# A change to a kernel

A Trainium2 kernel in raw Bass. Each change is traced through the code before it is run; then its result is given, and at the end why.

## The inputs

From the reference program:

~~~python
kernel_name = 'mk_macaron_d1_jaxref_r2_a7ff87'
~~~

The reference program's inputs, by name, type and shape:

~~~text
L0_attn_x: float32 [1, 4096, 1024]
L0_attn_W_in: float32 [2048, 1024]
L0_attn_conv_w: float32 [1024, 4]
L0_attn_conv_b: float32 [1024]
L0_attn_W_xproj: float32 [96, 1024]
L0_attn_W_dt: float32 [1024, 64]
L0_attn_b_dt: float32 [1024]
L0_attn_A_log: float32 [1024, 16]
L0_attn_Dskip: float32 [1024]
L0_attn_W_out: float32 [1024, 1024]
L0_ffn_weight: float32 [1024, 1024]
L0_ffn_bias: float32 [1024]
~~~

## The kernel

This version passes the check below. Parts that the changes do not touch are left out, as marked.

~~~python
from contextlib import ExitStack
import concourse.bass as bass
from concourse import mybir
ALU = mybir.AluOpType
ACT = mybir.ActivationFunctionType
AX_X = mybir.AxisListType.X
F32 = mybir.dt.float32
F16 = mybir.dt.float16
I32 = mybir.dt.int32
RADD = bass.bass_isa.ReduceOp.add
RABSMAX = bass.bass_isa.ReduceOp.absmax
P = 128
L, D = 4096, 1024
NS = 16
R = 64
G = D // P
# ... lines 17 to 19 left out
TT1 = T1 // P
# ... lines 21 to 30 left out
def wait(eng, sem, count):
    if isinstance(count, int) and count <= 0:
        return
    eng.wait_ge(sem, count)
# ... lines 35 to 38 left out
def prepare_weights(nc, sem, w_ffn, w_in, w_out, tern, wu, consts, ident, split_dram):
# ... lines 40 to 43 left out
    with ExitStack() as ctx:
# ... lines 45 to 52 left out
        part_done, total_done, small = sem("w_part_done"), sem("w_total_done"), sem("w_small")
        factor_done, hi_done, lo_done = sem("w_factor_done"), sem("w_hi_done"), sem("w_lo_done")
        tern_step, parts_stored, ident_step = sem("tern_step"), sem("w_parts_stored"), sem("ident_step")
        with nc.Block() as block:
# ... lines 57 to 91 left out
            def _(dve):
                steps = [0]
                def link(ins):
                    steps[0] += 1
                    ins.then_inc(small, 1)
                    dve.wait_ge(small, steps[0])
# ... lines 98 to 145 left out
def row_stats(dve, nc, row, stats, mv, vn, idle, chain, ready, read, k):
    for h in range(2):
        ins = nc.vector.bn_stats(stats[:, 6 * h:6 * h + 6], row[:, h * HALF:(h + 1) * HALF])
    ins.then_inc(chain, 1)
    wait(dve, chain, k * 2 + 1)
    nc.vector.memset(idle, 0.0)
    nc.vector.bn_aggr(mv[:, 0:2], stats[:, 0:12]).then_inc(chain, 1)
    wait(dve, chain, k * 2 + 2)
    wait(dve, read, k)
    nc.vector.tensor_scalar(vn[:, 0:1], mv[:, 1:2], EPS, 1.0 / (XS * XS), ALU.add, ALU.mult)
    nc.vector.tensor_scalar(vn[:, 1:2], mv[:, 0:1], -1.0, None, ALU.mult).then_inc(ready, 1)
def row_scale(pool, nc, vn, minus_half, sn, ready, chain, done, used, k):
    wait(pool, ready, k + 1)
    wait(pool, used, k)
    nc.gpsimd.tensor_tensor(sn[:, 0:1], vn[:, 0:1], minus_half, ALU.pow).then_inc(chain, 1)
    wait(pool, chain, k + 1)
    nc.gpsimd.tensor_tensor(sn[:, 1:2], vn[:, 1:2], sn[:, 0:1], ALU.mult).then_inc(done, 1)
def first_pass(nc, sem, ins, tern, wu, consts, ident, dram):
    with ExitStack() as ctx:
# ... lines 165 to 173 left out
        xin = [sb(f"xin{i}", [P, D]) for i in range(2)]
        x1 = [sb(f"x1_{i}", [P, D]) for i in range(2)]
        xn = [sb(f"xn{i}", [P, D]) for i in range(2)]
        xt = sb("xt", [P, 2, G, P], F16)
        xz = [sb(f"xz{i}", [P, 2, 2, G, T2], F16) for i in range(2)]
        up = [sb(f"up{i}", [P, T1 + 3]) for i in range(2)]
        acc = [sb(f"acc{i}", [P, T1]) for i in range(2)]
        halo = sb("halo", [P, G, 3])
        u = [sb(f"u{i}", [P, G, T1]) for i in range(2)]
        ud = [sb(f"ud{i}", [P, T1]) for i in range(2)]
        y0 = [sb(f"y0_{i}", [P, TT1, 2 * P]) for i in range(2)]
        xdbl = sb("xdbl", [R + 2 * NS, T1])
        ct = sb("ct", [P, TT1, NS])
        rel = [sb(f"rel{i}", [P, T1]) for i in range(2)]
        ex = [sb(f"ex{i}", [P, T1]) for i in range(2)]
        lg = [sb(f"lg{i}", [P, T1]) for i in range(2)]
        res = sb("res", [P, T1])
        dt = [sb(f"dt{i}", [P, T1]) for i in range(2)]
        dtu = [sb(f"dtu{i}", [P, T1]) for i in range(2)]
        small = sb("small1", [P, 64])
        stats = [small[:, 0:12], small[:, 12:24]]
        mv = [small[:, 24:26], small[:, 26:28]]
        vn = [small[:, 28:30], small[:, 30:32]]
        sn = [small[:, 32:34], small[:, 34:36]]
        minus_half = consts["minus_half"]
        def bank(name, shape=(P, HALF)):
            return ctx.enter_context(nc.psum_tensor(name, list(shape), F32))
        p_tr = [bank(f"p_tr{i}") for i in range(2)]
        p_ffn = [bank(f"p_ffn{i}") for i in range(2)]
        p_u = [bank(f"p_u{i}") for i in range(2)]
        p_s = [bank(f"p_s{i}") for i in range(2)]
        const_loaded, const_done = sem("const_loaded1"), sem("const_done1")
        x_loaded = [sem(f"x_loaded{i}") for i in range(2)]
        xb_done, x1_done = sem("xb_done"), sem("x1_done")
        x1_stored = [sem(f"x1_stored{i}") for i in range(2)]
        ln_chain = [sem(f"ln{i}_chain") for i in range(2)]
        stats_ready = [sem(f"stats{i}_ready") for i in range(2)]
        pow_done = [sem(f"pow{i}_done") for i in range(2)]
        scale_ready = [sem(f"scale{i}_ready") for i in range(2)]
        xn_done = [sem(f"xn{i}_done") for i in range(2)]
        tr_full = [sem(f"tr_full{i}") for i in range(2)]
        hi_done = [sem(f"hi_done{i}") for i in range(2)]
        tr_split = [sem(f"tr_split{i}") for i in range(2)]
        ffn_full = sem("ffn_full")
        xz_stored = [sem(f"xz_stored{i}") for i in range(2)]
        u_full, up_done, conv_chain, conv_done = sem("u_full"), sem("up_done"), sem("conv_chain"), sem("conv_done")
        silu_done = sem("silu_done")
        s_full = [sem(f"s_full{i}") for i in range(2)]
        s_free = [sem(f"s_free{i}") for i in range(2)]
        ud_done, y0_stored = sem("ud_done"), [sem(f"y0_stored{i}") for i in range(2)]
        b_stored, ct_stored = sem("b_stored"), sem("ct_stored")
# ... lines 225 to 233 stand in the diff
        def s_units(j, phase, kinds="xycd"):
            before = sum(per_phase[j][:phase]) + sum(sum(n) for n in per_phase[:j])
            return [(v, *units[v]) for v in range(before, before + per_phase[j][phase]) if units[v][0] in kinds]
        def s_units_before(j, phase):
            if phase:
                return s_units(j, phase - 1, "d")
            return s_units(j - 1, 3, "d") if j else []
        def unit_at(d, kind, g):
            v = units.index((kind, g))
            return v % 2, d * NU + v // 2 + 1
        def had_u(i, j):
            before = i if j else i - 1
            return not isinstance(i, int) or 0 <= before < C1
        def drive(eng, step, prologue=None):
            if prologue:
                prologue()
            for j in range(TT1):
                step(-1, 1, j, True, False, False)
            for j in range(TT1):
                step(0, 0, j, True, True, False)
            for j in range(TT1):
                step(1, 1, j, True, True, True)
            with eng.Fori(0, (C1 - 4) // 2) as turn:
                for o in range(2):
                    for j in range(TT1):
                        step(turn * 2 + 2 + o, o, j, True, True, True)
            for j in range(TT1):
                step(C1 - 2, C1 % 2, j, True, True, True)
            for j in range(TT1):
                step(C1 - 1, (C1 - 1) % 2, j, False, True, True)
            for j in range(TT1):
                step(C1, C1 % 2, j, False, False, True)
        with nc.Block() as block:
            @block.sync
            def _(sp):
                loads = [(wx[:], ins["W_xproj"].rearrange("(g p) m -> p g m", p=P)), (wdt[:], ins["W_dt"]),
                         (half_bias[:], ins["bias"].partition_broadcast(P)),
                         (conv_w[:], ins["conv_w"].rearrange("(g p) k -> p g k", p=P)),
                         (conv_b[:], ins["conv_b"].rearrange("(g p) -> p g", p=P)),
                         (dt_b[:], ins["b_dt"].rearrange("(g p) -> p g", p=P)),
                         (dskip[:], ins["Dskip"].rearrange("(g p) -> p g", p=P))]
                def load_x(k, b, row):
                    wait_alone(sp, xn_done[0], k - 1)
                    wait_alone(sp, xb_done, k - 1)
                    sp.dma_start(xin[b][:], ins["x"][bass.ds(row, P), :]).then_inc(x_loaded[b], 16)
                load_x(0, 0, 0)
                load_x(1, 1, P)
                with nc.allow_non_contiguous_dma(reason="small constants"):
                    for dst, src in loads:
                        sp.dma_start(dst, src).then_inc(const_loaded, 16)
                def s_stores(d, j, phase):
                    for v, kind, g in s_units(j, phase, "xcy") + s_units_before(j, phase):
                        if kind == "x":
                            wait_alone(sp, s_free[v % 2], d * NU + v // 2 + 1)
                            sp.dma_start(dram["b"][bass.ds(d * 2, 2)].rearrange("h n t -> n h t"),
                                         xdbl[R:R + NS, :].rearrange("n (h t) -> n h t", h=2)).then_inc(b_stored, 16)
                        if kind == "c":
                            wait_alone(sp, s_free[v % 2], d * NU + v // 2 + 1)
# ... lines 292 to 294 left out
                        if kind == "y" and g % 2:
                            wait_alone(sp, s_free[v % 2], d * NU + v // 2 + 1)
# ... lines 297 to 305 left out
                def step(i, par, j, f_on, u_on, s_on):
                    f, k = i + 1, (i + 1) * TT1 + j
                    if s_on:
                        s_stores(i - 1, j, 0)
                        s_stores(i - 1, j, 1)
                    if f_on:
                        wait_alone(sp, x1_done, k * 2 + 2)
                        sp.dma_start(dram["x1"][bass.ds(k * P, P), :], x1[j % 2][:]).then_inc(x1_stored[j % 2], 16)
                        if not last(k + 1):
                            load_x(k + 2, j % 2, k * P + 2 * P)
                    if s_on:
                        s_stores(i - 1, j, 2)
                        s_stores(i - 1, j, 3)
                    if f_on and j == TT1 - 1:
                        for b in range(2):
                            wait_alone(sp, tr_split[b], k * 2 + 2)
# ... lines 322 to 334 left out
            def _(pool):
                def prologue():
                    row_scale(pool, nc, vn[0], minus_half, sn[0], stats_ready[0], pow_done[0], scale_ready[0],
                              xn_done[0], 0)
                def s_work(d, dpar, j, phase):
                    for v, kind, g in s_units_before(j, phase):
                        q = d * G + g
                        wait(pool, dt_done, q + 1)
                        wait(pool, dt_stored[g % 2], (d * (G // 2) + g // 2) * 32)
                        nc.gpsimd.tensor_tensor(dtu[g % 2][:], dt[g % 2][:], u[dpar][:, g, :], ALU.mult).then_inc(dtu_done, 1)
                def step(i, par, j, f_on, u_on, s_on):
                    k = (i + 1) * TT1 + j
                    if f_on:
                        wait(pool, x_loaded[j % 2], ((i + 1) * 2 + j // 2 + 1) * 16)
# ... lines 349 to 352 left out
                        nc.gpsimd.tensor_tensor(x1[j % 2][:], xin[j % 2][:], half_bias[:], ALU.add).then_inc(xb_done, 1)
                    if s_on:
                        s_work(i - 1, 1 - par, j, 0)
                        s_work(i - 1, 1 - par, j, 1)
                    if f_on:
                        if not last(k):
                            row_scale(pool, nc, vn[0], minus_half, sn[0], stats_ready[0], pow_done[0],
                                      scale_ready[0], xn_done[0], k + 1)
                        row_scale(pool, nc, vn[1], minus_half, sn[1], stats_ready[1], pow_done[1],
                                  scale_ready[1], xn_done[1], k)
                    if s_on:
                        s_work(i - 1, 1 - par, j, 2)
                        s_work(i - 1, 1 - par, j, 3)
                drive(pool, step, prologue)
            @block.scalar
            def _(act):
                def normalise(n, src, k):
                    wait(act, scale_ready[n], k + 1)
                    wait(act, tr_full[1], k * 2 - 1 + n)
                    nc.scalar.activation(xn[n][:], src, ACT.Identity, bias=sn[n][:, 1:2],
                                         scale=sn[n][:, 0:1]).then_inc(xn_done[n], 1)
                def high(n, k, dst, b):
                    wait(act, tr_full[b], k * 2 + n + 1)
                    nc.scalar.activation(dst, p_tr[b][:].rearrange("p (g t) -> p g t", g=4), ACT.Copy).then_inc(hi_done[b], 1)
                def u_work(i, g):
                    q = i * G + g
                    wait(act, u_full, q + 1)
                    wait(act, conv_done, q - 1)
                    nc.scalar.activation(up[g % 2][:, 3:3 + T1], p_u[g % 2][:], ACT.Copy,
                                         scale=consts["u_scale"]).then_inc(up_done, 1)
                def silu(i, par, g):
                    q = i * G + g
                    wait(act, conv_done, q + 1)
                    if g == 0:
                        wait(act, dtu_done, (i - 1) * G)
                        wait(act, ud_done, (i - 1) * G)
                    nc.scalar.activation(u[par][:, g, :], acc[g % 2][:], ACT.Silu).then_inc(silu_done, 1)
                def s_work(d, j, phase):
                    for v, kind, g in s_units(j, phase, "xd"):
                        if kind == "x":
                            wait(act, s_full[v % 2], d * NU + v // 2 + 1)
                            wait(act, b_stored, d * 16)
                            b, m = unit_at(d - 1, "d", G - 1)
                            wait(act, s_full[b], m)
                            nc.scalar.activation(xdbl[:], p_s[v % 2][0:R + 2 * NS, :], ACT.Copy).then_inc(s_free[v % 2], 1)
                        if kind == "d":
                            q = d * G + g
                            wait(act, s_full[v % 2], d * NU + v // 2 + 1)
                            wait(act, dt_done, q - 1)
                            nc.scalar.activation(rel[g % 2][:], p_s[v % 2][:], ACT.Relu, bias=dt_b[:, g:g + 1])
                            nc.scalar.activation(ex[g % 2][:], p_s[v % 2][:], ACT.Abs, bias=dt_b[:, g:g + 1]
                                                 ).then_inc(s_free[v % 2], 1)
                            wait(act, s_free[v % 2], d * NU + v // 2 + 1)
                            nc.scalar.activation(ex[g % 2][:], ex[g % 2][:], ACT.Exp, scale=-1.0).then_inc(exp_done, 1)
                            wait(act, exp_done, q + 1)
                            nc.scalar.activation(lg[g % 2][:], ex[g % 2][:], ACT.Ln, bias=1.0).then_inc(ln_done, 1)
                def prologue():
                    act.wait_ge(x_loaded[0], 16)
                    act.wait_ge(const_loaded, 16 * 7)
                    nc.scalar.mul(half_bias[:], half_bias[:], 0.5).then_inc(const_done, 1)
                    normalise(0, xin[0][:], 0)
# ... lines 414 to 441 stand in the diff
                            wait(act, xz_stored[1 - par], (f - (1 - par)) * 16)
                        for b in range(2):
# ... lines 444 to 449 stand in the diff
                def low(n, k, src_hi, dst, b):
                    wait(dve, hi_done[b], k * 2 + n + 1)
                    nc.vector.tensor_tensor(dst, p_tr[b][:].rearrange("p (g t) -> p g t", g=4), src_hi,
                                            ALU.subtract).then_inc(tr_split[b], 1)
                def conv(i, g):
                    q = i * G + g
                    src, dst = up[g % 2], acc[g % 2]
                    nc.vector.tensor_copy(src[:, 0:3], halo[:, g, :]).then_inc(conv_chain, 1)
                    wait(dve, conv_chain, q * 4 + 1)
                    wait(dve, up_done, q + 1)
                    wait(dve, silu_done, q - 1)
                    nc.vector.tensor_scalar(dst[:], src[:, 0:T1], conv_w[:, g, 0:1], conv_b[:, g:g + 1],
                                            ALU.mult, ALU.add).then_inc(conv_chain, 1)
                    for tap in (1, 2):
                        wait(dve, conv_chain, q * 4 + 1 + tap)
                        nc.vector.scalar_tensor_tensor(out=dst[:], in0=src[:, tap:tap + T1], scalar=conv_w[:, g, tap:tap + 1],
                                                       in1=dst[:], op0=ALU.mult, op1=ALU.add).then_inc(conv_chain, 1)
                    nc.vector.tensor_copy(halo[:, g, :], src[:, T1:T1 + 3])
                    wait(dve, conv_chain, q * 4 + 4)
                    nc.vector.scalar_tensor_tensor(out=dst[:], in0=src[:, 3:3 + T1], scalar=conv_w[:, g, 3:4],
                                                   in1=dst[:], op0=ALU.mult, op1=ALU.add).then_inc(conv_done, 1)
                def s_work(d, dpar, j, phase):
                    for v, kind, g in s_units(j, phase, "cy") + s_units_before(j, phase):
                        q = d * G + g
                        if kind == "c":
                            wait(dve, s_full[v % 2], d * NU + v // 2 + 1)
                            wait(dve, ct_stored, d * 16)
                            nc.vector.tensor_copy(ct[:], p_s[v % 2][:, 0:TT1 * P].rearrange(
                                "p (t n) -> p t n", t=TT1)[:, :, R + NS:R + 2 * NS]).then_inc(s_free[v % 2], 1)
                        if kind == "y":
                            wait(dve, s_full[v % 2], d * NU + v // 2 + 1)
                            wait(dve, y0_stored[g // 2 % 2], (d * 2 + g // 4) * 16)
                            nc.vector.tensor_copy(y0[g // 2 % 2][:, :, (g % 2) * P:(g % 2 + 1) * P],
                                                  p_s[v % 2][:].rearrange("p (t n) -> p t n", t=TT1)).then_inc(s_free[v % 2], 1)
                            if g + 2 < G:
                                times_dskip(d, dpar, g + 2)
                        if kind == "d":
                            wait(dve, dt_done, q)
                            wait(dve, exp_done, q + 1)
                            nc.vector.tensor_scalar(res[:], ex[g % 2][:], 1.0, -1.0, ALU.add, ALU.add).then_inc(sp_chain, 1)
                            wait(dve, sp_chain, q * 3 + 1)
                            nc.vector.tensor_tensor(res[:], ex[g % 2][:], res[:], ALU.subtract).then_inc(sp_chain, 1)
                            wait(dve, ln_done, q + 1)
                            wait(dve, sp_chain, q * 3 + 2)
                            nc.vector.tensor_tensor(res[:], lg[g % 2][:], res[:], ALU.add).then_inc(sp_chain, 1)
                            wait(dve, sp_chain, q * 3 + 3)
                            wait(dve, dtu_done, q - 1)
                            wait(dve, dt_stored[g % 2], (d * (G // 2) + g // 2) * 32)
                            nc.vector.tensor_tensor(dt[g % 2][:], res[:], rel[g % 2][:], ALU.add).then_inc(dt_done, 1)
                def times_dskip(d, dpar, g):
                    b, m = unit_at(d, "y", g - 2) if g >= 2 else unit_at(d - 1, "y", g + 6)
                    wait(dve, s_full[b], m)
                    wait(dve, silu_done, d * G + g + 1)
                    nc.vector.tensor_scalar(ud[g % 2][:], u[dpar][:, g, :], dskip[:, g:g + 1], None,
                                            ALU.mult).then_inc(ud_done, 1)
                def prologue():
                    nc.vector.memset(halo[:], 0.0)
                    dve.wait_ge(x_loaded[0], 16)
                    row_stats(dve, nc, xin[0], stats[0], mv[0], vn[0], small[:, 40:41], ln_chain[0], stats_ready[0], scale_ready[0], 0)
                    dve.wait_ge(const_loaded, 16 * 7)
# ... lines 510 to 532 stand in the diff
                            nc.vector.scalar_tensor_tensor(out=x1[j % 2][:, h * HALF:(h + 1) * HALF], in0=p_ffn[h][:],
                                                           scalar=consts["ffn_scale"],
                                                           in1=x1[j % 2][:, h * HALF:(h + 1) * HALF],
                                                           op0=ALU.mult, op1=ALU.add).then_inc(x1_done, 1)
                        wait(dve, x1_done, k * 2 + 2)
                        row_stats(dve, nc, x1[j % 2], stats[1], mv[1], vn[1], small[:, 41:42], ln_chain[1], stats_ready[1],
                                  scale_ready[1], k)
                    if s_on:
                        s_work(d, 1 - par, j, 2)
                    if f_on:
# ... lines 543 to 552 stand in the diff
                def turn(n, k):
                    wait(pe, xn_done[n], k + 1)
                    for b in range(2):
                        wait(pe, tr_split[b], k * 2 + n)
                        for q in range(4):
                            g = 4 * b + q
# ... lines 559 to 569 stand in the diff
                        mm.then_inc(ffn_full, 1)
                def u_product(i, par, g):
                    wait(pe, up_done, i * G + g - 1)
                    n = 0
                    for kk in range(G):
                        for wa, xa in ((0, 0), (0, 1), (1, 0)):
                            mm = nc.tensor.matmul(p_u[g % 2][:].rearrange("p (h t) -> p h t", h=2),
                                                  wu[wa][:, kk, g * P:(g + 1) * P], xz[par][:, xa, :, kk, :],
                                                  start=(n == 0), stop=(n == 3 * G - 1))
                            n += 1
                    mm.then_inc(u_full, 1)
                def s_work(d, dpar, j, phase):
                    for v, kind, g in s_units(j, phase):
                        wait(pe, s_free[v % 2], d * NU + v // 2)
                        ps = p_s[v % 2]
                        if kind == "x":
                            wait(pe, silu_done, d * G + G)
                            for q in range(G):
                                mm = nc.tensor.matmul(ps[0:R + 2 * NS, :], wx[:, q, :], u[dpar][:, q, :],
                                                      start=(q == 0), stop=(q == G - 1))
                        if kind == "y":
                            wait(pe, ud_done, d * G + g + 1)
                            for t in range(TT1):
                                mm = nc.tensor.transpose(ps[:, t * P:(t + 1) * P], ud[g % 2][:, t * P:(t + 1) * P], ident[:])
                        if kind == "c":
                            wait(pe, s_free[x_bank], d * NU + 1)
                            for t in range(TT1):
                                mm = nc.tensor.transpose(ps[:, t * P:t * P + R + 2 * NS], xdbl[:, t * P:(t + 1) * P],
                                                         ident[0:R + 2 * NS, 0:R + 2 * NS])
                        if kind == "d":
                            wait(pe, s_free[x_bank], d * NU + 1)
                            mm = nc.tensor.matmul(ps[:], wdt[:, g * P:(g + 1) * P], xdbl[0:R, :], start=True, stop=True)
                        mm.then_inc(s_full[v % 2], 1)
                x_bank = unit_at(0, "x", 0)[0]
                def prologue():
                    pe.wait_ge(const_loaded, 16 * 7)
                def step(i, par, j, f_on, u_on, s_on):
                    k = (i + 1) * TT1 + j
                    if s_on:
# ... lines 609 to 631 stand in the diff
        def sb(name, shape, dt=F32):
            return ctx.enter_context(nc.sbuf_tensor(name, shape, dt))
        wz = sb("wz", [P, 2, G, D], F16)
        wo = sb("wo", [P, 2, G, D], F16)
        half_bias = sb("half_bias2", [P, D])
        neg_a = sb("neg_a", [P, G, NS])
        carry = sb("carry", [P, NS, G])
        dt = [sb(f"dt_{i}", [P, G, T2]) for i in range(2)]
        dtu = [sb(f"dtu_{i}", [P, G, T2]) for i in range(2)]
        ct = [sb(f"ct_{i}", [P, TT2, NS]) for i in range(2)]
        NB = 2
        bb = [sb(f"bb{i}", [P, NB, T2]) for i in range(2)]
        dbu = [sb(f"dbu{i}", [P, G // 2, T2]) for i in range(4)]
        h = [sb(f"h{i}", [P, G, T2]) for i in range(2)]
        y = [[sb(f"y{i}{t}", [P, D]) for t in range(TT2)] for i in range(2)]
        xz = sb("xz_2", [P, 2, G, T2], F16)
        x1 = [sb(f"x1_2{t}", [P, D]) for t in range(TT2)]
        q = [sb(f"q{i}", [P, HALF]) for i in range(2 * TT2)]
        tokt = sb("tokt", [P, 2, G, P], F16)
        xn = sb("xn_2", [P, D])
        o = [sb(f"o{i}", [P, HALF]) for i in range(2)]
        small = sb("small2", [P, 48])
        stats, mv, vn, sn = small[:, 0:12], small[:, 12:14], small[:, 14:16], small[:, 16:18]
        gs = [small[:, 20 + 8 * t:28 + 8 * t] for t in range(TT2)]
        def banks(name, n, shape=(P, HALF)):
            return [ctx.enter_context(nc.psum_tensor(f"{name}{i}", list(shape), F32)) for i in range(n)]
        p_da = banks("p_da", 2)
        p_ht = banks("p_ht", TT2, (P, D))
        p_g = banks("p_g", 2)
        const_loaded, w_loaded, a_done, bias_done = (sem(n) for n in ("const_loaded2", "w2_loaded", "a_done", "bias2_done"))
        carry_set = sem("carry_set")
        dt_loaded = [sem(f"dt2_loaded{i}") for i in range(2)]
        y_loaded = [sem(f"y2_loaded{i}") for i in range(2)]
        b_loaded = [sem(f"b2_loaded{i}") for i in range(2)]
        xz_loaded = sem("xz2_loaded")
        x1_loaded = [sem(f"x1_2_loaded{t}") for t in range(TT2)]
        da_done, dbu_done, scan_done, carry_done = (sem(n) for n in ("da_done", "dbu_done", "scan_done", "carry_done"))
        ht_full = [sem(f"ht_full{t}") for t in range(TT2)]
        y_added = [sem(f"y_added{t}") for t in range(TT2)]
        g_full = [sem(f"g_full{i}") for i in range(2)]
        g_free = [sem(f"g_free{i}") for i in range(2)]
        th_done, gate_done = sem("th_done"), sem("gate_done")
        tok_chain, tok_scale, y_scaled, hi_done = (sem(n) for n in ("tok_chain", "tok_scale", "y_scaled", "hi2_done"))
        ln_chain, stats_ready, pow_done, scale_ready, xn_done = (
            sem(n) for n in ("ln2_chain", "stats2_ready", "pow2_done", "scale2_ready", "xn2_done"))
        xb_done, fin_done = sem("xb2_done"), sem("fin_done")
        o_stored = [sem(f"o_stored{i}") for i in range(2)]
        FFN = {0: [("f", 1, 0)], 1: [("f", 1, 1)]}
        OUT = {4: [("t", 0, 0), ("t", 0, 1)], 5: [("o", 0, 0)], 6: [("o", 0, 1)], 7: [("t", 1, 0), ("t", 1, 1)],
# ... lines 681 to 701 left out
        def drive(eng, body, prologue):
# ... lines 703 to 705 left out
            with eng.Fori(0, (C2 - 4) // 2) as turn:
                body(turn * 2 + 2, 0)
                body(turn * 2 + 3, 1)
            for i in range(C2 - 2, C2 + 2):
                body(i, i % 2)
        with nc.Block() as block:
            @block.sync
            def _(sp):
# ... lines 714 to 742 left out
                def load_x1(c, t):
                    wait_alone(sp, fin_done, ((c - 1) * TT2 + t + 1) * 2)
                    sp.dma_start(x1[t][:], dram["x1"][bass.ds(c * T2 + t * P, P), :]).then_inc(x1_loaded[t], 16)
# ... lines 746 to 783 left out
            def _(pool):
# ... lines 785 to 807 left out
                def add_bias(c, t):
                    wait(pool, xn_done, c * TT2 + t + 1)
                    nc.gpsimd.tensor_tensor(x1[t][:], x1[t][:], half_bias[:], ALU.add).then_inc(xb_done, 1)
                def finish(i, c, t, x):
# ... lines 812 to 814 left out
                    nc.gpsimd.tensor_tensor(o[x][:], o[x][:], x1[t][:, x * HALF:(x + 1) * HALF], ALU.add).then_inc(fin_done, 1)
                def body(i, par):
                    e_on, c_on, z_on = flags(i)
                    for n in range(NS):
# ... lines 819 to 831 left out
                        if c_on:
                            if n in (2, 3):
                                gate(i - 1, 1 - par, n - 2)
                            if n in (9, 14):
                                row_scale(pool, nc, vn, consts["minus_half"], sn, stats_ready, pow_done, scale_ready,
# ... lines 837 to 845 left out
            def _(act):
# ... lines 847 to 882 left out
                def normalise(i, c, t):
                    wait(act, scale_ready, c * TT2 + t + 1)
                    if not (isinstance(i, int) and i == 1 and t == 0):
                        b, m = place(i if t else i - 1, "n", 1 - t, 1)
                        wait(act, g_full[b], m + 1)
                    nc.scalar.activation(xn[:], x1[t][:], ACT.Identity, bias=sn[:, 1:2], scale=sn[:, 0:1]).then_inc(xn_done, 1)
                def body(i, par):
                    e_on, c_on, z_on = flags(i)
                    c = i - 1
                    for n in range(NS):
# ... lines 893 to 902 left out
                        if c_on:
# ... lines 904 to 907 left out
                            if n == 9:
                                normalise(i, c, 0)
                            if n in (12, 15):
                                high(i, "n", n // 15)
                            if n == 14:
                                normalise(i, c, 1)
                drive(act, body, prologue)
            @block.vector
            def _(dve):
# ... lines 917 to 944 left out
                def low(i, kind, t):
                    before = {("t", 0): 0, ("t", 1): 2, ("n", 0): 4, ("n", 1): 6}[kind, t]
                    for x in range(2):
                        b, m = place(i, kind, t, x)
                        wait(dve, hi_done, (i - 1) * 8 + before + x + 1)
                        nc.vector.tensor_tensor(tokt[:, 1, 4 * x:4 * x + 4, :], p_g[b][:].rearrange("p (g t) -> p g t", g=4),
                                                tokt[:, 0, 4 * x:4 * x + 4, :], ALU.subtract).then_inc(g_free[b], 1)
                def add_product(i, t, x):
# ... lines 953 to 957 left out
                    half = x1[t][:, x * HALF:(x + 1) * HALF]
# ... lines 959 to 975 left out
                def body(i, par):
                    e_on, c_on, z_on = flags(i)
                    for n in range(NS):
# ... lines 979 to 989 left out
                        if c_on:
# ... lines 991 to 994 left out
                            if n in (7, 12):
# ... lines 996 to 999 left out
                                row_stats(dve, nc, x1[t], stats, mv, vn, small[:, 40:41], ln_chain, stats_ready,
                                          scale_ready, (i - 1) * TT2 + t)
# ... lines 1002 to 1069 left out
def macaron_block(nc, ins, out):
    dram = {
        "x1": nc.dram_tensor("x1_scratch", [L, D], F32, kind="Internal").ap(),
        "xz": nc.dram_tensor("xz_scratch", [C2, 2, P, G * T2], F16, kind="Internal").ap(),
        "y0": nc.dram_tensor("y0_scratch", [L, D], F32, kind="Internal").ap(),
        "dt": nc.dram_tensor("dt_scratch", [C2, P, G, T2], F32, kind="Internal").ap(),
        "dtu": nc.dram_tensor("dtu_scratch", [C2, P, G, T2], F32, kind="Internal").ap(),
        "b": nc.dram_tensor("b_scratch", [C2, NS, T2], F32, kind="Internal").ap(),
        "ct": nc.dram_tensor("ct_scratch", [L, NS], F32, kind="Internal").ap(),
# ... lines 1079 to 1109 left out
~~~

## The check

Each version is built for the chip and then run in the instruction-level simulator with its race detector on. The run must end, and the outputs must be finite and agree with the reference within bounds. A version can fail by a data race, a semaphore race, a deadlock, NaN or inf, wrong values, a read of memory that it has not written, or a refusal by the build. The simulator fills memory that was never written with NaN and refuses most reads of bytes that still belong to an earlier tile.

## Change 1, to the kernel above

~~~diff
--- before.py
+++ after.py
@@ -225,9 +225,9 @@
         abs_done, exp_done, ln_done = sem("abs_done"), sem("exp_done"), sem("ln_done")
         sp_chain, dt_done, dtu_done = sem("softplus_chain"), sem("dt_done"), sem("dtu_done")
         dt_stored = [sem(f"dt_stored{i}") for i in range(2)]
-        units = [("y", 0), ("x", 0), ("y", 1), ("c", 0), ("y", 2), ("d", 0), ("y", 3), ("d", 1), ("d", 2), ("y", 4),
-                 ("d", 3), ("d", 4), ("y", 5), ("d", 5), ("d", 6), ("y", 6), ("d", 7), ("y", 7)]
-        per_phase = [(1, 1, 1, 2), (1, 1, 1, 1), (1, 1, 1, 1), (1, 2, 1, 1)]
+        units = [("y", 0), ("y", 1), ("x", 0), ("c", 0), ("d", 0), ("y", 2), ("d", 1), ("d", 2), ("y", 3), ("d", 3),
+                 ("y", 4), ("d", 4), ("y", 5), ("d", 5), ("d", 6), ("y", 6), ("d", 7), ("y", 7)]
+        per_phase = [(1, 1, 1, 1), (1, 1, 1, 2), (1, 1, 1, 1), (1, 2, 1, 1)]
         NU = len(units) // 2
         def last(k):
             return isinstance(k, int) and k + 1 >= L // P
@@ -414,28 +414,26 @@
                 def step(i, par, j, f_on, u_on, s_on):
                     f = i + 1
                     k = f * TT1 + j
+                    before = (i if j else i - 1, (2 * j - 1) % G)
+                    if had_u(i, j):
+                        u_work(*before)
                     if f_on:
                         wait(act, ffn_full, k * 2)
                         for b in range(2):
                             high(0, k, xt[:, 0, 4 * b:4 * b + 4, :], b)
+                    if s_on:
+                        s_work(i - 1, j, 0)
+                        s_work(i - 1, j, 1)
+                    if f_on and not last(k):
+                        normalise(0, xin[(j + 1) % 2][:], k + 1)
                     if had_u(i, j):
-                        silu(i if j else i - 1, par if j else 1 - par, (2 * j - 1) % G)
-                    if s_on:
-                        s_work(i - 1, j, 0)
+                        silu(before[0], par if j else 1 - par, before[1])
+                    if s_on:
+                        s_work(i - 1, j, 2)
+                    if f_on:
+                        normalise(1, x1[j % 2][:], k)
                     if u_on:
                         u_work(i, 2 * j)
-                    if f_on and not last(k):
-                        normalise(0, xin[(j + 1) % 2][:], k + 1)
-                    if s_on:
-                        s_work(i - 1, j, 1)
-                    if u_on:
-                        silu(i, par, 2 * j)
-                    if f_on:
-                        normalise(1, x1[j % 2][:], k)
-                    if s_on:
-                        s_work(i - 1, j, 2)
-                    if u_on:
-                        u_work(i, 2 * j + 1)
                     if f_on:
                         if j == 0:
                             wait(act, u_full, (f - 1) * G)
@@ -444,6 +442,8 @@
                             high(1, k, xz[1 - par][:, 0, j // 2, 4 * b:4 * b + 4, (j % 2) * P:(j % 2 + 1) * P], b)
                     if s_on:
                         s_work(i - 1, j, 3)
+                    if u_on:
+                        silu(i, par, 2 * j)
                 drive(act, step, prologue)
             @block.vector
             def _(dve):
@@ -510,23 +510,19 @@
                 def step(i, par, j, f_on, u_on, s_on):
                     f, d = i + 1, i - 1
                     k = f * TT1 + j
-                    if s_on and j == 0:
-                        times_dskip(d, 1 - par, 0)
-                        times_dskip(d, 1 - par, 1)
                     if f_on:
                         for b in range(2):
                             low(0, k, xt[:, 0, 4 * b:4 * b + 4, :], xt[:, 1, 4 * b:4 * b + 4, :], b)
+                    if had_u(i, j):
+                        conv(i if j else i - 1, (2 * j - 1) % G)
                     if s_on:
                         s_work(d, 1 - par, j, 0)
-                    if f_on and not last(k):
-                        wait(dve, x_loaded[(j + 1) % 2], (f * 2 + (j + 1) // 2 + 1) * 16)
-                        row_stats(dve, nc, xin[(j + 1) % 2], stats[0], mv[0], vn[0], small[:, 40:41], ln_chain[0],
-                                  stats_ready[0], scale_ready[0], k + 1)
-                    if u_on:
-                        conv(i, 2 * j)
-                    if s_on:
                         s_work(d, 1 - par, j, 1)
                     if f_on:
+                        if not last(k):
+                            wait(dve, x_loaded[(j + 1) % 2], (f * 2 + (j + 1) // 2 + 1) * 16)
+                            row_stats(dve, nc, xin[(j + 1) % 2], stats[0], mv[0], vn[0], small[:, 40:41], ln_chain[0],
+                                      stats_ready[0], scale_ready[0], k + 1)
                         wait(dve, xb_done, k + 1)
                         for h in range(2):
                             wait(dve, ffn_full, k * 2 + h + 1)
@@ -543,10 +539,13 @@
                         for b in range(2):
                             hi, lo = (xz[1 - par][:, a, j // 2, 4 * b:4 * b + 4, (j % 2) * P:(j % 2 + 1) * P] for a in range(2))
                             low(1, k, hi, lo, b)
+                    if u_on:
+                        conv(i, 2 * j)
                     if s_on:
                         s_work(d, 1 - par, j, 3)
-                    if u_on:
-                        conv(i, 2 * j + 1)
+                    if u_on and j == TT1 - 1:
+                        times_dskip(i, par, 0)
+                        times_dskip(i, par, 1)
                 drive(dve, step, prologue)
             @block.tensor
             def _(pe):
@@ -559,11 +558,11 @@
                             mm = nc.tensor.transpose(p_tr[b][:, q * P:(q + 1) * P], xn[n][:, g * P:(g + 1) * P], ident[:])
                         mm.then_inc(tr_full[b], 1)
                 def ffn(k):
-                    for b in range(2):
-                        wait(pe, tr_split[b], k * 2 + 1)
                     wait(pe, x1_done, k * 2)
                     for h in range(2):
                         for g in range(G):
+                            if h == 0 and g % 4 == 0:
+                                wait(pe, tr_split[g // 4], k * 2 + 1)
                             for a in range(2):
                                 mm = nc.tensor.matmul(p_ffn[h][:], xt[:, a, g, :], tern[:, g, h * HALF:(h + 1) * HALF],
                                                       start=(g == 0 and a == 0), stop=(g == G - 1 and a == 1))
@@ -609,23 +608,23 @@
                         s_work(i - 1, 1 - par, j, 0)
                     if f_on:
                         turn(0, k)
+                    if s_on:
+                        s_work(i - 1, 1 - par, j, 1)
+                    if f_on:
+                        ffn(k)
+                    if s_on:
+                        s_work(i - 1, 1 - par, j, 2)
                     if u_on:
                         if j == 0:
                             for b in range(2):
                                 wait(pe, tr_split[b], (i * TT1 + TT1) * 2)
                         u_product(i, par, 2 * j)
-                    if s_on:
-                        s_work(i - 1, 1 - par, j, 1)
                     if f_on:
-                        ffn(k)
-                    if s_on:
-                        s_work(i - 1, 1 - par, j, 2)
+                        turn(1, k)
+                    if s_on:
+                        s_work(i - 1, 1 - par, j, 3)
                     if u_on:
                         u_product(i, par, 2 * j + 1)
-                    if f_on:
-                        turn(1, k)
-                    if s_on:
-                        s_work(i - 1, 1 - par, j, 3)
                 drive(pe, step, prologue)
 def second_pass(nc, sem, ins, tern, consts, ident, split_dram, dram, out):
     with ExitStack() as ctx:
~~~

### Trace

1. The diff in order:
   - `units`/`per_phase`: x moves from index 1 to 2, y1 to index 1, and several d/y units move. This touches banks `p_s[v % 2]`, `s_full`, `s_free`, `x_bank` and `xdbl`.
   - ACT step: odd `u_work` moves to the next step, odd `silu` later in its own. `silu(i, par, 2*j)` moves to the end and `normalise` moves.
   - ACT tail: the same even `silu`.
   - DVE step: odd `conv` moves to the next step, `times_dskip` for g 0 and 1 moves to the end of the previous chunk, and `row_stats` follows phase 1.
   - DVE tail: even `conv` follows `low(1, ...)`.
   - PE `ffn`: the `tr_split` waits move inside the loop.
   - PE step: both `u_product` calls move.

2. The unit table. `per_phase` sums to 4+5+4+5 = 18 and NU = 9. The (j, phase) cells are:
   - j=0: y0 | y1 | x(v=2) | c(v=3)
   - j=1: d0(4) | y2(5) | d1(6) | d2(7), y3(8)
   - j=2: d3(9) | y4(10) | d4(11) | y5(12)
   - j=3: d5(13) | d6(14), y6(15) | d7(16) | y7(17)

   No d sits in (3,3), so `s_units_before` loses none at the chunk edge, where j=0 returns `[]`. The y order stays 0 to 7 and the d order 0 to 7, so the q counts hold.

3. Odd u units. For i=0, j=0, `had_u` gives before=-1 and skips. For i=1, j=0 it gives chunk 0, g=7. At i=C1, j=0 it gives C1-1 and runs, while j>0 skips. PE issues `u_product(i, par, 2*j + 1)` at the end of step j, and ACT `u_work(*before)` opens step j+1. `u_product` g=2 in step 1 waits for `up_done` >= iG+1, which is u_work g=0 in ACT step 0. g=3 waits for iG+2, which is g=1 at the start of ACT step 1. Each u unit is still handled once and in order.

4. Does conv/silu form a cycle? DVE conv(2j-1) needs that u_work and silu(2j-3), from mid ACT step j-1. DVE conv(2j) needs silu(2j-2), at the end of ACT step j-1. ACT `silu(before...)` needs conv(2j-1), which DVE runs after `low(0, ...)`. That in turn needs `high(0, ...)`, earlier on ACT. x on PE waits for `silu_done` at d*G+8, reached in ACT j=0 before phase 2. No cycle.

5. Does `times_dskip(i, par, 0/1)` overwrite a live `ud`? At chunk i it waits for `unit_at(i-1, "y", 6)`: v=15, bank 1, count (i-1)*9+8. For g=1 it waits for y7: v=17, count i*9. PE issues y7 in step i, j=3, phase 3, needing only ud 7 of chunk i-1, made when y5 is copied. For i=0 the counts are -1 and 0 and are skipped. silu 0 and 1 of chunk i finish earlier. `silu` g=0 requires `ud_done` >= (i-1)*G; all 8 of chunk i-2 precede the early two of chunk i-1, so the count keeps its meaning.

6. `ffn`: at h=0 it waits for `tr_split[0]` before g=0 and `tr_split[1]` before g=4, at 2k+1. Group g reads `xt[:, a, g, :]`, written by half g//4, and h=1 comes later in PE order. That covers every read.

7. The softplus chain: ACT d7 in (3,2) waits for `dt_done` covering d5, which DVE does in (3,1) before its phase 2. d6 in (3,1) needs d4, done in DVE (2,3). d4 in (2,2) needs d2, done in DVE (2,0). Pool makes dtu in the same phases, before its `row_scale`. No engine waits on a later place in another's program among the printed lines; some SP store lines are left out.

8. The x bank. Now v=2, so `x_bank = unit_at(0, "x", 0)[0]` = 0, and x's own release is increment d*9 + 2 on `s_free[0]`. Consumers still use `wait(pe, s_free[x_bank], d * NU + 1)`. In the old table x was v=1: bank 1, first increment, and +1 was exact. Now +1 on bank 0 is y0's release by DVE. PE x itself already waited for `s_free[0]` >= d*9 + v//2 = d*9+1, so the consumers' wait adds nothing.

9. Does another wait cover the d units? d0 is v=4, and its bank wait is `s_free[0]` >= d*9+2, exactly x's release. Later d units follow it on PE. They are ordered.

10. Does another wait cover c? c is v=3, and its bank wait is `s_free[1]` >= d*9+1, which is y1's release. Its transposes read `xdbl[:, t * P:(t + 1) * P]`. The writer is ACT: `nc.scalar.activation(xdbl[:], p_s[v % 2][0:R + 2 * NS, :], ACT.Copy)`, announced as `s_free[0]` = d*9+2. Neither wait of c asks for that.

11. Could work between x and c order it indirectly? With f_on, PE runs `turn(1, k)` between phases 2 and 3, which waits for `xn_done[1]` >= k+1. ACT issues that `normalise(1, ...)` after `s_work(i - 1, j, 2)`, which holds the xdbl copy. The Trainium skill's PSUM page says ScalarE's queue is strict FIFO, so the first and middle trips have an indirect order.

12. The last trips. `step(C1 - 1, ..., False, True, True)` has no `turn`. At j=0 PE runs x, `u_product(i, par, 0)`, then c; the u_product waits for `up_done` >= i*G-1 (u_work g=6 of the previous chunk) and older `tr_split` counts, none of which needs the xdbl copy. `step(C1, ..., False, False, True)` has only x then c. With d = C1-1, c waits for `s_free[0]` >= d*9+1 and `s_free[1]` >= d*9+1, both obtainable from y0 and y1.

13. In step C1 ACT cannot start the copy until x's `s_full[0]` increment, and PE proceeds to c's transposes without a completion from ACT. The read of `xdbl` and the ACT write are unordered across engines. The stale bytes are chunk d-1's finite values, so NaN is unlikely, and ct would be wrong where the read wins.

14. Could it be a semaphore race instead? The +1 threshold on `s_free[0]` was already required by PE before x, so x's increment cannot be what meets it. The count is merely too low.

15. Weighing: steps 3 to 7 show no cycle and no overwritten buffer. Step 12 gives a missing order on `xdbl` between ScalarE and TensorE in the last two chunks, certain in structure on any schedule. Wrong ct values would be its consequence, and the race detector should report the access pair first. The forecast is a data race.

Verdict before the run: it fails with a data race (chance of passing: 4 in 100).

### Result

The version failed with a data race.

~~~text
RaceCondition: Single-core race (core 0)
READ(xdbl) without proper synchronization with prior op WRITE(xdbl) which is Activation instruction #507, but this READ is only synchronized with Activation instructions through #506.
Prior Instruction I-2702 : ACT Activation wait:S[s_full0]>=54 out=[dt.float32@xdbl_set:[[512, 96], [1, 512]]] in=[dt.float32@p_s0_set:[[512, 96], [1, 512]], 0, 1, 0] func=ActivationFunctionType.Copy  update:S[s_free0]++1
Current Instruction I-8618 :  PE Matmult wait:S[s_free0]>=55 out=[dt.float32@p_s1_set:[[512, 128], [1, 96]]] in=[dt.float32@ident_set:[[128, 96], [1, 96]], dt.float32@xdbl_set:[[512, 96], [1, 128]]] start_tensor_calc=True stop_tensor_calc=True is_transpose=True tile_size=(128, 128) tile_position=(0, 0) 
~~~

## Trying a fix

Steps 8, 10 and 12 found it. Matmult I-8618 waits for `s_free0` >= 55 = 6*9+1, unit y0's release; ACT's `xdbl` write I-2702 releases unit x at 56. A repair must derive the count from x's slot, also in the twin d wait.

~~~diff
--- before.py
+++ after.py
@@ -592,13 +592,13 @@
                                 mm = nc.tensor.transpose(ps[:, t * P:(t + 1) * P], ud[g % 2][:, t * P:(t + 1) * P], ident[:])
                         if kind == "c":
-                            wait(pe, s_free[x_bank], d * NU + 1)
+                            wait(pe, s_free[x_bank], d * NU + x_count)
                             for t in range(TT1):
                                 mm = nc.tensor.transpose(ps[:, t * P:t * P + R + 2 * NS], xdbl[:, t * P:(t + 1) * P],
                                                          ident[0:R + 2 * NS, 0:R + 2 * NS])
                         if kind == "d":
-                            wait(pe, s_free[x_bank], d * NU + 1)
+                            wait(pe, s_free[x_bank], d * NU + x_count)
                             mm = nc.tensor.matmul(ps[:], wdt[:, g * P:(g + 1) * P], xdbl[0:R, :], start=True, stop=True)
                         mm.then_inc(s_full[v % 2], 1)
-                x_bank = unit_at(0, "x", 0)[0]
+                x_bank, x_count = unit_at(0, "x", 0)
                 def prologue():
                     pe.wait_ge(const_loaded, 16 * 7)
~~~

`unit_at(0, "x", 0)` gives bank 0 and count 2, so c and d now wait for d*9+2, the release attached to the `xdbl` copy. ACT reaches that copy in phase 2, before anything that needs PE's phase 3, so no cycle appears. The next increment of `s_free[0]` comes from d0, whose matmul follows c's wait on PE. The remaining risk is a second fault in the reordered steps or in left-out store lines. Chance of passing: 88 in 100.

The patched version passed the check.

The pass confirms that the `xdbl` race is gone and that no second fault shows in the check; the patched version was not run on a chip. The patch cures the fault and keeps the new unit order. The `c` hunk closes the race. The `d` hunk was not tested alone: d0's own bank wait already asks for d*9+2, and the later d units follow d0 on PE, so "must" was too strong for the twin `d` wait. No other printed wait uses the fixed count.

## Why change 1 failed

The Trainium skill's big-picture page gives the rule: engines synchronize only through semaphores, and unsynced access to one memory is a real hazard. In the passing kernel `x` stood at v = 1 and made the first release of bank 1 in each chunk, so a wait for d*9+1 on that bank was exactly the copy's completion. A chip could transpose stale `xdbl`.

The trace in hindsight. The forecast of a data race was right. Steps 8 and 10 to 12 decided it, and step 9 holds too: d0 is covered by its bank wait.

Step 5 says of y7 "needing only ud 7 of chunk i-1"; y7 also waits for y6's release of bank 1, which VectorE makes earlier, so the conclusion stands.

Step 7 is false in "Pool makes dtu in the same phases, before its `row_scale`": Pool runs phases 0 and 1 before the `row_scale` calls and phases 2 and 3 after them. It also rested on left-out SP lines; the pass of the patched version, which keeps this schedule, settles its doubt about a cycle.

Step 12's "has only x then c" leaves out y0 and y1, which that step also runs at j=0, before x. Step 13 follows the last chunk, while the race was reported one chunk earlier, in a step that step 12 had included.

To carry over. When a change reorders a unit table, recompute which release of its bank each unit makes and compare it with every fixed count waited on. Check this in the drain steps too, where a disabled block may have carried the order.
